# A change to a kernel

A Trainium2 kernel in Tile for eight cores. Each change is traced through the code before it is run; then its result is given, and at the end why.

## The inputs

From the reference program:

~~~python
kernel_name = 'mk_adj_resnorm_d2_adj_r2_8fed75'
_drawn_inputs = setup_float32
def setup_float32(seed: int=0):
    np.random.seed(seed)
    _w = jnp.asarray
    def _rec_inputs():
        import jax
        import jax.numpy as jnp
        _gk = jax.random.key(0)
        x = -0.0005207 + 1.001 * jax.random.normal(jax.random.fold_in(_gk, 1), (8192, 128), jnp.float32)
        _a = jax.random.bernoulli(jax.random.fold_in(_gk, 2), 0.000976562, (8192, 8192))
        _a = jnp.logical_or(_a, jnp.eye(8192, dtype=bool))
        _af = _a.astype(jnp.float32)
        _af = _af * jax.random.uniform(jax.random.fold_in(_gk, 3), (8192, 8192), jnp.float32, 0.05, 1)
        adj = _af
        return (x, adj)
    x, adj = _rec_inputs()
    def _L0_gnn_setup():
        import jax, jax.numpy as jnp
        import numpy as np
        IN_DIM = 128
        OUT_DIM = 128
        N = 8192
        key = jax.random.key(0)
        k_x, k_adj, k_w, k_b = jax.random.split(key, 4)
        x = jax.random.normal(k_x, (N, IN_DIM), dtype=jnp.float32)
        adj = jax.random.uniform(k_adj, (N, N), dtype=jnp.float32)
        bound = 1.0 / np.sqrt(2 * IN_DIM)
        W = jax.random.uniform(k_w, (OUT_DIM, 2 * IN_DIM), dtype=jnp.float32, minval=-bound, maxval=bound)
        b = jax.random.uniform(k_b, (OUT_DIM,), dtype=jnp.float32, minval=-bound, maxval=bound)
        return {'x': x, 'adj': adj, 'W': W, 'b': b}
    _L0_gnn_all = _L0_gnn_setup()
    _L0_gnn_in = {k: v for k, v in _L0_gnn_all.items() if k in ('W', 'b')}
    del _L0_gnn_all
    def _L1_gnn_setup():
        import jax, jax.numpy as jnp
        import numpy as np
        ALPHA = 0.1
        N, F = (8192, 128)
        key = jax.random.key(0)
        k1, k2, k3 = jax.random.split(key, 3)
        x = jax.random.normal(k1, (N, F), dtype=jnp.float32)
        adj = jax.random.uniform(k2, (N, N), dtype=jnp.float32)
        h = jax.random.normal(k3, (N, F), dtype=jnp.float32)
        return {'x': x, 'adj': adj, 'h': h}
    _L1_gnn_all = _L1_gnn_setup()
    _L1_gnn_in = {k: v for k, v in _L1_gnn_all.items() if k in ('h',)}
    del _L1_gnn_all
    return {'x': x, 'adj': adj, 'L0_gnn_W': _L0_gnn_in['W'], 'L0_gnn_b': _L0_gnn_in['b'], 'L1_gnn_h': _L1_gnn_in['h']}
def setup_float32(seed=0):
    import zlib
    import numpy as np
    out = dict(_drawn_inputs(seed))
    spreads = {}
    factors = {}
    for name, (base, spread) in spreads.items():
        noise = np.random.default_rng([zlib.crc32(name.encode()), seed]).standard_normal(out[name].shape)
        drawn = base * np.exp(spread * noise) if base else spread * noise
        out[name] = jnp.asarray(drawn.astype(out[name].dtype))
    for name, factor in factors.items():
        out[name] = (out[name] * factor).astype(out[name].dtype)
    return out
def setup_inputs():
    return {k: jnp.asarray(v).astype(jnp.bfloat16) for k, v in setup_float32(0).items()}
~~~

## The kernel

This version passes the check below.

~~~python
from collections import deque
from concourse import bass, mybir
from concourse.masks import make_identity
FP = mybir.dt.float32
BF = mybir.dt.bfloat16
ALU = mybir.AluOpType
ACT = mybir.ActivationFunctionType
ENG = mybir.EngineType
GROUPS = [list(range(8))]
EPS = 1e-5
NQ = 8
FG = ((0, 1), (2, 3), (4, 5), (6,), (7,))
BANK = ((0, 0), (0, 1), (1, 0), (1, 1), (2, 0), (2, 1), (1, 2), (3, 0))
FGOF = {q: g for g, qs in enumerate(FG) for q in qs}
HN = 6
PREFETCH = 3
MM = 0.066
X1_WAIT, X1_LAST = 6.6, 3.8
def pace():
    t, ts = 3.5, []
    for n in range(4 * NQ):
        if n:
            t += 3.2 if n < 4 else 1.55
            if n > 4 and n % 4 == 1:
                t += 1.1 if n == 9 else 0.95
            if n == 28:
                t += 0.8
        ts.append(t)
    return ts
def input_shard_spec():
    return {
        "adj": (("core_a", "core_b"), None),
        "L1_gnn_h": (("core_a", "core_b"), None),
    }
def place(b, k):
    return 6 * b + k if k < 6 else 2 * k + b
def kernel(tc, ins, outs):
    nc = tc.nc
    x, adj, W, b, h = (ins[k] for k in ("x", "adj", "L0_gnn_W", "L0_gnn_b", "L1_gnn_h"))
    out = outs[0]
    pid = nc.sync.partition_id()
    blk = pid // 2
    half = pid % 2
    apid = nc.scalar.partition_id()
    with (
        tc.sbuf_pool(name="const", bufs=1) as cpool,
        tc.sbuf_pool(name="wk", bufs=2) as wk,
        tc.psum_pool(name="pacc", bufs=1) as pacc,
        tc.manual_schedule(engines={ENG.PE, ENG.DVE, ENG.Activation, ENG.SP, ENG.Pool}),
    ):
        idb = cpool.tile([128, 128], BF, name="idb")
        make_identity(nc, idb[:])
        ones = cpool.tile([1, 128], BF, name="ones")
        nc.gpsimd.memset(ones[:], 1.0)
        mhalf = cpool.tile([128, 2], FP, name="mhalf")
        nc.gpsimd.memset(mhalf[:], -0.5)
        epst = cpool.tile([128, 1], FP, name="epst")
        nc.gpsimd.memset(epst[:], EPS)
        eps2 = cpool.tile([128, 1], FP, name="eps2")
        nc.gpsimd.memset(eps2[:], EPS / 0.81)
        seven = cpool.tile([128, 8], FP, name="seven")
        nc.gpsimd.memset(seven[:], 1.0)
        warm = cpool.tile([128, 1], FP, name="warm")
        nc.scalar.activation(warm[:], seven[:, bass.ds(apid, 1)], ACT.Abs_reciprocal_sqrt, bias=epst[:])
        wsb = cpool.tile([128, 256], BF, name="wsb")
        bsb = cpool.tile([1, 128], BF, name="bsb")
        xown = cpool.tile([128, 8, 128], BF, name="xown")
        wT = cpool.tile([128, 2, 128], BF, name="wT")
        xT = cpool.tile([128, 8, 128], BF, name="xT", tag="xT")
        adjT = [cpool.tile([128, 32, 128], FP, name=f"adjT{q}") for q in range(NQ)]
        x1all = [cpool.tile([128, 8, 128], BF, name=f"x1all{q}") for q in range(NQ)]
        x1t = cpool.tile([128, 8, 128], FP, name="x1t")
        adjv = adj[:, :].rearrange("(p s) (a g m) -> s a g p m", p=128, a=4, g=4)
        xv = x[:, :].rearrange("(a p k) d -> a p k d", a=4, k=16)
        hv = h[:, :].rearrange("(p s) d -> p s d", s=16)
        def ln_stats(y, n):
            st = wk.tile([128, n, 6], FP, name=f"st{n}")
            mv = wk.tile([128, n, 2], FP, name=f"mv{n}")
            for k in range(n):
                nc.vector.bn_stats(st[:, k, :], y[:, k, :])
            for k in range(n):
                nc.vector.bn_aggr(mv[:, k, :], st[:, k, :])
            return mv
        def ln_norm_pool(y, mv, dst, n):
            rs = wk.tile([128, n, 1], FP, name=f"rs{n}")
            nc.gpsimd.tensor_scalar(rs[:], mv[:, :, 1:2], EPS, None, ALU.add)
            nc.gpsimd.tensor_tensor(rs[:], rs[:], mhalf[:, 0:n].unsqueeze(2), ALU.pow)
            for k in range(n):
                nc.gpsimd.tensor_scalar(dst[:, k, :], y[:, k, :], mv[:, k, 0:1], rs[:, k, :], ALU.subtract, ALU.mult)
        def ln_norm(y, mv, dst, n, eps=None):
            rs = wk.tile([128, n, 1], FP, name=f"rs{n}")
            nc.scalar.activation(rs[:], mv[:, :, 1:2], ACT.Abs_reciprocal_sqrt, bias=(eps or epst)[:])
            for k in range(n):
                nc.vector.tensor_scalar(dst[:, k, :], y[:, k, :], mv[:, k, 0:1], rs[:, k, :], ALU.subtract, ALU.mult)
        acc = [pacc.tile([128, 4, 128], FP, name=f"acc{i}") for i in range(4)]
        def blockT(q, a, kk):
            return adjT[q][:, a * 8 + kk // 2, :].bitcast(BF).rearrange("p (i e) -> p e i", e=2)[:, kk % 2, :]
        scr = acc[3][:, 0, :]
        wps = [pacc.tile([128, 4, 128], FP, name=f"wp{i}") for i in range(2)]
        todo = sorted(((rc, kc, a) for rc in range(NQ) for kc in range(NQ) for a in range(4)),
                      key=lambda u: (FGOF[u[0]], u[1], u[0], u[2]))
        started, laid, avail = set(), set(), {}
        clk = {"pe": 0.0}
        def l1_mm(rc, kc, a):
            bank, i = BANK[rc]
            for r in (2 * a, 2 * a + 1):
                nc.tensor.matmul(acc[bank][:, i, :], lhsT=blockT(rc, a, place(r % 2, kc)),
                                 rhs=x1all[kc][:, r, :], start=bank not in started and rc != 7,
                                 stop=(kc == NQ - 1 and r == 7), skip_group_check=True)
                started.add(bank)
            clk["pe"] += 2 * MM
        def l1_until(t, most=1000):
            while clk["pe"] < t and most:
                most -= 1
                u = next((u for u in todo if (u[0], u[2]) in laid and clk["pe"] >= avail.get(u[1], 1e9)), None)
                if u is None:
                    nxt = min((v for v in avail.values() if v > clk["pe"]), default=t)
                    clk["pe"] = min(t, nxt)
                else:
                    todo.remove(u)
                    l1_mm(*u)
        st8 = {}
        def send(cc, i, dst, mine):
            inc = cc.remote_dma_broadcast_einops(dst, mine, remote_sem=cc.sems[i], repeat="R p f -> S p R f")
            cc.wait_inc(cc.sems[i], inc, acquire=[dst])
        def epi_a(q):
            y = wk.tile([128, 1, 128], FP, name="y1")
            nc.vector.scalar_tensor_tensor(y[:, 0, :], wps[q // 4][:, q % 4, :], 0.0, xown[:, q, :], ALU.max, ALU.add)
            st8["ln"] = (y, ln_stats(y, 1))
        def epi_b(q):
            x1 = wk.tile([128, 1, 128], BF, name="x1")
            (ln_norm if q == NQ - 1 else ln_norm_pool)(*st8["ln"], x1, 1)
            send(st8["cc"], q, x1all[q][:], x1[:, 0, :])
            if q < HN:
                nc.gpsimd.tensor_copy(x1t[:, q, :], x1[:, 0, :])
            else:
                nc.gpsimd.tensor_add(x1t[:, q, :], x1t[:, q, :], x1[:, 0, :])
        ov = out[:, :].rearrange("(a p s) d -> p a (s d)", a=4, s=16)
        ogs = [cpool.tile([128, 8, len(qs), 128], BF, name=f"og{g}") for g, qs in enumerate(FG)]
        def leave(g, o):
            n, k0 = len(FG[g]), FG[g][0]
            og = ogs[g]
            send(st8["cc"], NQ + g, og[:].rearrange("p r k d -> p r (k d)"), o[:].rearrange("p k d -> p (k d)"))
            if n == 1:
                s = place(0, k0)
                nc.sync.dma_start(out=ov[:, :, s * 128:(s + 2) * 128], in_=og[:].rearrange("p (a b) k d -> p a (b k d)", b=2))
                return
            for bb in range(2):
                s = place(bb, k0)
                nc.sync.dma_start(out=ov[:, :, s * 128:(s + n) * 128],
                                  in_=og[:].rearrange("p (a b) k d -> b p a (k d)", b=2)[bb])
        with (
            tc.sbuf_pool(name="xp", bufs=1) as xpool,
            tc.sbuf_pool(name="nat", bufs=4) as npool,
            tc.collective(replica_groups=GROUPS, shared_outs=[t[:] for t in (*x1all, *ogs)], sems=NQ + len(FG)) as cc,
        ):
            st8["cc"] = cc
            nats = deque()
            def load_x(a):
                nc.sync.dma_start(out=xall[:, a].rearrange("p k d -> p (k d)"),
                                  in_=xv[a].rearrange("p k d -> p (k d)"))
            def load(n):
                if n >= 4 * NQ:
                    return
                q, a = n // 4, n % 4
                if n < 4:
                    load_x(n)
                nt = npool.tile([128, 4, 512], BF, name="nat")
                nc.sync.dma_start(
                    out=nt[:],
                    in_=adjv[bass.ds(place(half, q), 1), a].rearrange("b g (c v) m -> (b g) c v m", v=4))
                nats.append(nt)
                if n == 2:
                    nc.sync.dma_start(out=wsb[:], in_=W[:, :])
                    nc.sync.dma_start(out=bsb[:], in_=b[:].unsqueeze(0))
                if n == 27:
                    hsb = st8["hsb"] = cpool.tile([128, 8, 128], BF, name="hsb", tag="xT")
                    nc.sync.dma_start(out=hsb[:, 0:6, :], in_=hv[:, bass.ds(place(half, 0), 6), :])
                    nc.sync.dma_start(out=hsb[:, 6:8, :],
                                      in_=hv.rearrange("p (k b) d -> b p k d", b=2)[bass.ds(half, 1), :, 6:8, :]
                                      .rearrange("b p k d -> (b p) k d"))
            xall = xpool.tile([128, 4, 16, 128], BF, name="xall")
            for n in range(PREFETCH):
                load(n)
            ts = pace()
            def dummy(k):
                for _ in range(k):
                    nc.tensor.matmul(scr, lhsT=idb[:], rhs=idb[:], start=True, stop=True)
            later = {}
            for n in range(4 * NQ):
                q, a = n // 4, n % 4
                if a == 0:
                    hps = pacc.tile([128, 128], FP, name="hps", tag="hps", bufs=2)
                load(n + PREFETCH)
                nt = nats.popleft()
                for i in range(0, 8, 4):
                    nc.vector.transpose(
                        adjT[q][:, a * 8 + i:a * 8 + i + 4, :].rearrange("p s (t v) -> p v s t", v=4),
                        nt[:].bitcast(FP).rearrange("p v (t s) -> p v s t", s=8)[:, :, i:i + 4])
                l1_until(ts[n])
                if n == 3:
                    for gg in range(2):
                        px = acc[gg][:].rearrange("p k d -> p (k d)").bitcast(BF).rearrange("p (k d) -> p k d", k=8)
                        for k in range(4):
                            nc.tensor.transpose(px[:, k, :], xown[:, gg * 4 + k, :], idb[:])
                        nc.scalar.copy(xT[:, gg * 4:(gg + 1) * 4, :], px[:, 0:4, :])
                if n < 4:
                    dummy((60, 14, 14, 6)[n])
                for kk in range(16):
                    nc.tensor.matmul(hps[:], lhsT=xall[:, a, kk, :], rhs=blockT(q, a, kk),
                                     start=(a == 0 and kk == 0), stop=(a == 3 and kk == 15))
                clk["pe"] = max(clk["pe"], ts[n]) + 16 * MM
                laid.add((q, a))
                if n == 2:
                    xf = xall[:].rearrange("p a s d -> p (a s) d")
                    row0 = apid // 2 * 16
                    nc.scalar.copy(xown[:, 0:6, :], xf[:, bass.ds(row0 + place(apid % 2, 0), 6), :])
                    for k in (6, 7):
                        nc.scalar.copy(xown[:, k, :], xf[:, bass.ds(row0 + place(apid % 2, k), 1), :].rearrange("p s d -> p (s d)"))
                    pw = acc[2][:].rearrange("p k d -> p (k d)").bitcast(BF).rearrange("p (k d) -> p k d", k=8)
                    for k in range(2):
                        nc.tensor.transpose(pw[:, k, :], wsb[:, k * 128:(k + 1) * 128], idb[:])
                    nc.scalar.copy(wT[:], pw[:, 0:2, :])
                if n == 29:
                    hsb = st8["hsb"]
                    nc.vector.scalar_tensor_tensor(x1t[:, 0:HN, :], hsb[:, 0:HN, :], 0.1, x1t[:, 0:HN, :],
                                                   ALU.mult, ALU.add)
                    nc.scalar.mul(x1t[:, HN:, :], hsb[:, HN:, :], 0.1)
                for act in later.pop(n, ()):
                    act()
                ks = {3: (0,), 4: (1, 2, 3), 9: (4, 5, 6, 7)}.get(n, ())
                for k in ks:
                    nc.tensor.matmul(wps[k // 4][:, k % 4, :], lhsT=ones[:], rhs=bsb[:], start=k % 4 == 0, stop=False,
                                     skip_group_check=True)
                for k in ks:
                    nc.tensor.matmul(wps[k // 4][:, k % 4, :], lhsT=xT[:, k, :], rhs=wT[:, 0, :], start=False,
                                     stop=False, skip_group_check=True)
                if a == 3:
                    hT = wk.tile([128, 128], BF, name="hT")
                    nc.scalar.copy(hT[:], hps[:])
                    l1_until(clk["pe"] + 0.55)
                    nc.tensor.matmul(wps[q // 4][:, q % 4, :], lhsT=hT[:], rhs=wT[:, 1, :],
                                     start=False, stop=True, skip_group_check=True)
                    clk["pe"] += 0.1
                    avail[q] = clk["pe"] + (X1_WAIT - 0.3 * (q == 0) if q < NQ - 1 else X1_LAST)
                    later[n + 1] = [lambda q=q: epi_a(q)]
                    later[n + 2] = [lambda q=q: epi_b(q)]
            for n in sorted(later):
                for act in later[n]:
                    act()
            l1_until(avail[NQ - 1])
            nc.scalar.mul(acc[3][:, 0, :], x1t[:, 7, :], 1 / 0.9)
            for g, qs in enumerate(FG):
                n, k0 = len(qs), qs[0]
                for u in [u for u in todo if u[0] in qs]:
                    l1_mm(*u)
                if g == len(FG) - 1:
                    y = acc[3][:, 0:1, :]
                    mv = ln_stats(y, 1)
                    o = wk.tile([128, 1, 128], BF, name="o1")
                    ln_norm(y, mv, o, 1, eps2)
                    leave(g, o)
                    continue
                y = wk.tile([128, n, 128], FP, name=f"y{n}")
                nc.vector.scalar_tensor_tensor(y[:], acc[BANK[k0][0]][:, BANK[k0][1]:BANK[k0][1] + n, :], 0.9, x1t[:, k0:k0 + n, :],
                                               ALU.mult, ALU.add)
                mv = ln_stats(y, n)
                o = wk.tile([128, n, 128], BF, name=f"o{n}")
                ln_norm(y, mv, o, n)
                leave(g, o)
~~~

## The check

Each version is built for the chip and then run in the instruction-level simulator with its race detector on. The run must end, and the outputs must be finite and agree with the reference within bounds. A version can fail by a data race, a semaphore race, a deadlock, NaN or inf, wrong values, a read of memory that it has not written, or a refusal by the build. The simulator fills memory that was never written with NaN and refuses most reads of bytes that still belong to an earlier tile. Tile gives a tile its slot at its first write; tiles of one tag take their slots in the order in which the code first writes them, while other ready work may be reordered; a deadlock over slots is found when the kernel is built.

## Change 1, to the kernel above

~~~diff
--- before.py
+++ after.py
@@ -52,8 +52,6 @@
         make_identity(nc, idb[:])
         ones = cpool.tile([1, 128], BF, name="ones")
         nc.gpsimd.memset(ones[:], 1.0)
-        mhalf = cpool.tile([128, 2], FP, name="mhalf")
-        nc.gpsimd.memset(mhalf[:], -0.5)
         epst = cpool.tile([128, 1], FP, name="epst")
         nc.gpsimd.memset(epst[:], EPS)
         eps2 = cpool.tile([128, 1], FP, name="eps2")
@@ -83,8 +81,7 @@
             return mv
         def ln_norm_pool(y, mv, dst, n):
             rs = wk.tile([128, n, 1], FP, name=f"rs{n}")
-            nc.gpsimd.tensor_scalar(rs[:], mv[:, :, 1:2], EPS, None, ALU.add)
-            nc.gpsimd.tensor_tensor(rs[:], rs[:], mhalf[:, 0:n].unsqueeze(2), ALU.pow)
+            nc.scalar.activation(rs[:], mv[:, :, 1:2], ACT.Abs_reciprocal_sqrt, bias=epst[:])
             for k in range(n):
                 nc.gpsimd.tensor_scalar(dst[:, k, :], y[:, k, :], mv[:, k, 0:1], rs[:, k, :], ALU.subtract, ALU.mult)
         def ln_norm(y, mv, dst, n, eps=None):
@@ -95,7 +92,6 @@
         acc = [pacc.tile([128, 4, 128], FP, name=f"acc{i}") for i in range(4)]
         def blockT(q, a, kk):
             return adjT[q][:, a * 8 + kk // 2, :].bitcast(BF).rearrange("p (i e) -> p e i", e=2)[:, kk % 2, :]
-        scr = acc[3][:, 0, :]
         wps = [pacc.tile([128, 4, 128], FP, name=f"wp{i}") for i in range(2)]
         todo = sorted(((rc, kc, a) for rc in range(NQ) for kc in range(NQ) for a in range(4)),
                       key=lambda u: (FGOF[u[0]], u[1], u[0], u[2]))
@@ -129,7 +125,7 @@
             st8["ln"] = (y, ln_stats(y, 1))
         def epi_b(q):
             x1 = wk.tile([128, 1, 128], BF, name="x1")
-            (ln_norm if q == NQ - 1 else ln_norm_pool)(*st8["ln"], x1, 1)
+            ln_norm(*st8["ln"], x1, 1)
             send(st8["cc"], q, x1all[q][:], x1[:, 0, :])
             if q < HN:
                 nc.gpsimd.tensor_copy(x1t[:, q, :], x1[:, 0, :])
@@ -183,10 +179,8 @@
             for n in range(PREFETCH):
                 load(n)
             ts = pace()
-            def dummy(k):
-                for _ in range(k):
-                    nc.tensor.matmul(scr, lhsT=idb[:], rhs=idb[:], start=True, stop=True)
-            later = {}
+            nc.tensor.matmul(acc[3][:, 0, :], lhsT=idb[:], rhs=idb[:], start=True, stop=True)
+            later, soon = {}, {}
             for n in range(4 * NQ):
                 q, a = n // 4, n % 4
                 if a == 0:
@@ -194,6 +188,9 @@
                 load(n + PREFETCH)
                 nt = nats.popleft()
                 for i in range(0, 8, 4):
+                    if i:
+                        for act in soon.pop(n, ()):
+                            act()
                     nc.vector.transpose(
                         adjT[q][:, a * 8 + i:a * 8 + i + 4, :].rearrange("p s (t v) -> p v s t", v=4),
                         nt[:].bitcast(FP).rearrange("p v (t s) -> p v s t", s=8)[:, :, i:i + 4])
@@ -204,8 +201,6 @@
                         for k in range(4):
                             nc.tensor.transpose(px[:, k, :], xown[:, gg * 4 + k, :], idb[:])
                         nc.scalar.copy(xT[:, gg * 4:(gg + 1) * 4, :], px[:, 0:4, :])
-                if n < 4:
-                    dummy((60, 14, 14, 6)[n])
                 for kk in range(16):
                     nc.tensor.matmul(hps[:], lhsT=xall[:, a, kk, :], rhs=blockT(q, a, kk),
                                      start=(a == 0 and kk == 0), stop=(a == 3 and kk == 15))
@@ -221,7 +216,7 @@
                     for k in range(2):
                         nc.tensor.transpose(pw[:, k, :], wsb[:, k * 128:(k + 1) * 128], idb[:])
                     nc.scalar.copy(wT[:], pw[:, 0:2, :])
-                if n == 29:
+                if n == 28:
                     hsb = st8["hsb"]
                     nc.vector.scalar_tensor_tensor(x1t[:, 0:HN, :], hsb[:, 0:HN, :], 0.1, x1t[:, 0:HN, :],
                                                    ALU.mult, ALU.add)
@@ -244,9 +239,9 @@
                     clk["pe"] += 0.1
                     avail[q] = clk["pe"] + (X1_WAIT - 0.3 * (q == 0) if q < NQ - 1 else X1_LAST)
                     later[n + 1] = [lambda q=q: epi_a(q)]
-                    later[n + 2] = [lambda q=q: epi_b(q)]
-            for n in sorted(later):
-                for act in later[n]:
+                    soon[n + 2] = [lambda q=q: epi_b(q)]
+            for acts in (later, soon):
+                for act in sum(acts.values(), []):
                     act()
             l1_until(avail[NQ - 1])
             nc.scalar.mul(acc[3][:, 0, :], x1t[:, 7, :], 1 / 0.9)
~~~

### Trace

1. Hunks in order.
 - Hunk 1 drops `mhalf` from pool `const`.
 - Hunk 2 rewrites `rs` in `ln_norm_pool`: one ScalarE activation replaces two Pool ops.
 - Hunk 3 drops the name `scr`, a view of `acc[3][:, 0, :]`.
 - Hunk 4 makes `epi_b` call `ln_norm` for every q, so `x1` is written by VectorE.
 - Hunk 5 replaces `dummy` with one matmul into `acc[3][:, 0, :]` and adds the dict `soon`.
 - Hunk 6 pops `soon[n]` between the two transposes of trip n.
 - Hunk 7 removes `dummy((60, 14, 14, 6)[n])`.
 - Hunk 8 moves the `hsb`/`x1t` block from n = 29 to n = 28.
 - Hunk 9 files `epi_b` in `soon` and rewrites the flush after the loop.

2. Names. `mhalf` was read only by the `pow` line, which is gone. `scr` was read only by `dummy`, also gone. `ln_norm_pool` stays defined but has no caller. `ln_norm(*st8["ln"], x1, 1)` binds y, mv, dst = x1, n = 1, and eps = None selects `epst`, which Pool memsets near the top. Nothing is undefined.

3. Operands of the new path. `rs` is [128,1,1] fp32 and `mv[:, :, 1:2]` is [128,1,1] fp32, both SBUF. The activation takes a [128,1] bias, which ScalarE allows. The VectorE `tensor_scalar` has one SBUF tensor input plus pointer scalars `mv[:, 0, 0:1]` and `rs[:, 0, :]`, both fp32 and all starting at partition 0. The two scalars share a dtype, as the Trainium skill's VectorE scalar-operand notes require. The output is bf16 in SBUF. All legal.

4. Does moving `epi_b` break the `st8["ln"]` hand-over? For q = 0, a == 3 at n = 3, so `later[4]` = epi_a(0) and `soon[5]` = epi_b(0). Trip 4 stores ln and trip 5 consumes it. For q = 3, n = 15: epi_a at 16, epi_b at 17, and epi_a(4) only at 20. For q = 6, n = 27: epi_a at 28, epi_b at 29. For q = 7, n = 31: keys 32 and 33 remain. Every earlier key lies in 4..29 and is popped on its trip. The flush walks `(later, soon)`: epi_a(7), then epi_b(7). `sum(acts.values(), [])` gives a one-element list each time. Each closure runs exactly once, in the right order.

5. Does the earlier `epi_b(6)` meet an uninitialised `x1t[:, 6, :]`? It executes `nc.gpsimd.tensor_add(x1t[:, q, :], x1t[:, q, :], ...)` in trip 29, ahead of the point where the old n == 29 block stood. That would have read unwritten bytes, but `if n == 28` now runs `nc.scalar.mul(x1t[:, HN:, :], ...)` one trip before, covering slots 6 and 7. Closed by that hunk.

6. The same move has a second side: the n = 28 `scalar_tensor_tensor` reads `x1t[:, 0:6, :]`. The writers are epi_b(0..5) at trips 5, 9, 13, 17, 21, 25. The last is 25, before 28. None writes those slots later, so 0.1·h is not lost.

7. Is `hsb` present at trip 28? `load(n + PREFETCH)` reaches 27 at trip 24, where the tile is made and both DMAs are issued. It takes the slot of `xT`, whose last readers are the matmuls for k = 4..7 at trip 9. The `nat` tile of load 27 reuses the slot of load 23, freed by trip 23's transposes. For `hsb`, VectorE at 28 waits on SP work that depends on earlier PE and VectorE work. There is no cycle.

8. What did the dummies do besides keep the array busy? Row block 7 uses `BANK[7] = (3, 0)` with `start=bank not in started and rc != 7`, so it never sets start. Before that, `nc.scalar.mul(acc[3][:, 0, :], x1t[:, 7, :], 1 / 0.9)` seeds the bank. The Trainium skill's PSUM page says ScalarE writes leave has_written bits alone, and a matmul without the first flag adds only where the bit is set. So some matmul must set those bits. The remaining `nc.tensor.matmul(acc[3][:, 0, :], lhsT=idb[:], rhs=idb[:], start=True, stop=True)` writes 128 partitions by 128 columns, all four quadrants, and sets every bit the group needs.

9. Can anything clear those bits between? `px` uses acc[0] and acc[1], `pw` uses acc[2]; `wps` and `hps` are other tiles in other banks. `BANK` gives bank 3 to rc = 7 alone. No start lands in bank 3 afterwards. One matmul does what 94 did.

10. Could an rc = 7 matmul be issued before the seed and then be overwritten? `l1_until` depends on `clk`, `ts`, `avail`, `laid`. The removed dummies never advanced `clk`, so the sequence of units is unchanged. Size check: a usual trip leaves 1.55 − 1.056 = 0.494, about 4 units of 0.132. Some 26 trips give about 105, the extra steps and the 0.55 gaps some 60 more, the final 3.8 about 29. That is roughly 190 as a loose upper figure, with the early waits for `avail[0]` taking units away, against 7·7·4 = 196 units for rc ≤ 6, kc ≤ 6, all sorted ahead of rc = 7. At trip 28 the lower rows still hold a backlog. The seed stays first.

11. Is `x1all[kc]` always filled in code order before a matmul reads it? For q = 0: ts[3] = 13.1, clk after trip 3 is about 14.8, avail about 21.1. Trip 5 has ts = 17.15, and the send is now before that trip's `l1_until`. Thus earlier than before. For q = 7 the flush sends before `l1_until(avail[NQ - 1])`. Writers precede readers.

12. Engine queues around the new order. In trip 5: VectorE transpose, ScalarE `rs`, VectorE `tensor_scalar`, Pool copy, VectorE transpose. ScalarE's `rs` waits for `mv` from trip 4, and ahead of it sit the `hT` and `xT` copies, which need only PE work of trips ≤ 3. PE's trip 5 matmuls wait on the second transpose, which waits on ScalarE. No arrow returns to PE trip 5. VectorE to ScalarE to VectorE is ordered by the framework's semaphores on `mv` and `rs`.

13. `x1` has two slots. VectorE's write of x1(q) waits for the send and the Pool copy of q − 2. The copy may stand behind `cc.wait_inc` for q − 2; which queue holds that wait is not printed. Even if Pool holds it, it needs peers' sends of q − 2, whose producers need q − 4, down to q = 0, which waits on no slot. Each `x1all` tile is written by one broadcast round and has its own `cc.sems[i]`, with 13 in all. No increment changes its wait, and no cross-core cycle forms.

14. Reading `x1` by send and Pool copy after a VectorE write is a cross-engine dependence on a tracked tile. The old q = 7 branch had this form, and the dependence comes from the tile access itself. Numerically, var + EPS through the activation replaces pow(−0.5), the same function. Space only shrinks: PSUM is 4 + 2 + 2 = 8 banks.

15. Weighing. The two risky places are the seeded bank 3 and the `x1t` initialisation. The first is closed by the single kept start matmul, the second by `if n == 28`. Neither leaves a fault on any schedule, and the remaining uncertainty is the unseen placement of `wait_inc`. The forecast is that the version will pass.

Verdict before the run: it passes the check (chance of passing: 92 in 100).

### Result

The version passed the check.

## Why change 1 passed

A near version read memory that it had not written, or went out of bounds:

~~~text
concourse.bass_interp.WorkerFailure: Worker process crashed during simulation: 1 (exit code 1), 2 (exit code 1), 3 (exit code 1), 4 (exit code 1), 5 (exit code 1), 6 (exit code 1), 7 (exit code 1), 8 (exit code 1)
Worker 1 raised RuntimeError: Attempt to read data for sbuf tensor x1t_145 (id: 33) accessed memory that's uninitialized
(The other workers' errors are in this exception's `raised`, and on stderr.)
~~~

From that version to this one:

~~~diff
--- before.py
+++ after.py
@@ -180,4 +180,5 @@
                 load(n)
             ts = pace()
+            nc.tensor.matmul(acc[3][:, 0, :], lhsT=idb[:], rhs=idb[:], start=True, stop=True)
             later, soon = {}, {}
             for n in range(4 * NQ):
@@ -216,5 +217,5 @@
                         nc.tensor.transpose(pw[:, k, :], wsb[:, k * 128:(k + 1) * 128], idb[:])
                     nc.scalar.copy(wT[:], pw[:, 0:2, :])
-                if n == 29:
+                if n == 28:
                     hsb = st8["hsb"]
                     nc.vector.scalar_tensor_tensor(x1t[:, 0:HN, :], hsb[:, 0:HN, :], 0.1, x1t[:, 0:HN, :],
~~~

The easiest place to break was `x1t`. `x1t[:, 6, :]` has two writers: `nc.scalar.mul(x1t[:, HN:, :], hsb[:, HN:, :], 0.1)` writes it first, then `epi_b(6)` adds to it with `nc.gpsimd.tensor_add(x1t[:, q, :], x1t[:, q, :], x1[:, 0, :])`. The row of q = 6 closes at n = 27, so `soon[29]` holds `epi_b(6)`. It is popped between the two transposes of trip 29, ahead of the place in that trip where the `hsb` block stood under `if n == 29:`. The line `if n == 28:` puts the seeding of slots 6 and 7 one trip earlier. The other side holds too: `epi_b(5)` runs at trip 25, so slots 0 to 5 are written before the block reads them.

The near version had `if n == 29:`. There the add reads slot 6 before any write. All eight workers crash, and the one message printed, worker 1's, says that reading "sbuf tensor x1t_145 (id: 33) accessed memory that's uninitialized". The message names the tensor, not the slot, but the code leaves only slot 6: slots 0 to 5 are first written by `tensor_copy`, at trip 25 at the latest, and slot 7 is seeded by the block and first read in the flush. The other line that differs, the matmul into `acc[3][:, 0, :]`, does not touch `x1t`, so it can neither cause nor cure this message; it matters for the bits of bank 3, which this run does not test. The rule comes from the message and the check: a read such as this `tensor_add`'s must follow a write of the same slot in the order the code gives it.

On a chip. No chip run of this version is shown, and a pass in the simulator leaves that open.

The trace in hindsight. The forecast was right, and step 5 decided it, with step 6 for the other side.

Step 10 is loose. "Some 26 trips" should be 24: `avail[0]` is about 21.1, after `ts[7]` = 20.25, so trips 8 to 31. Of "the 0.55 gaps" only the last adds time, since `ts` fixes the next target after each of the others. Recounted, the model clock leaves about 156 units, under 196. The trace also skipped a stage: before `avail[6]`, about 64.5, only 168 lower units are eligible, and about 122 are issued by then. The seed stays first.

Step 13 rested on an unprinted queue for `wait_inc`. By default that call holds no engine, so its fallback argument was unneeded, and the doubt kept in step 15 is void.

To carry over. When an accumulating step such as `epi_b` is moved earlier in an unrolled loop, check for each value of its index at which it accumulates that the statement which initialises its destination is still traced before it, and that values read by that statement are already written.
